# A change to a kernel

A Trainium2 kernel in raw Bass. Each change is traced through the code before it is run; then its result is given, and at the end why.

## The inputs

From the reference program:

~~~python
kernel_name = 'mk_seq_preln_d2_jaxref_r8_6b8b0d'
~~~

The reference program's inputs, by name, type and shape:

~~~text
L0_attn_x: float32 [4, 512, 128]
L0_attn_Wd_q_w: float32 [128, 64]
L0_attn_Wd_q_b: float32 [64]
L0_attn_Wu_q_w: float32 [64, 128]
L0_attn_Wu_q_b: float32 [128]
L0_attn_Wq_r_w: float32 [64, 128]
L0_attn_Wq_r_b: float32 [128]
L0_attn_Wk_r_w: float32 [128, 128]
L0_attn_Wk_r_b: float32 [128]
L0_attn_Wd_kv_w: float32 [128, 64]
L0_attn_Wd_kv_b: float32 [64]
L0_attn_Wu_k_w: float32 [64, 128]
L0_attn_Wu_k_b: float32 [128]
L0_attn_Wu_v_w: float32 [64, 128]
L0_attn_Wu_v_b: float32 [128]
L0_attn_Wo_w: float32 [128, 128]
L0_attn_Wo_b: float32 [128]
L0_ffn_Wqkv: float32 [6, 128, 3072]
L0_ffn_q_scale: float32 [6, 64]
L0_ffn_k_scale: float32 [6, 64]
L0_ffn_Wo: float32 [6, 1024, 128]
L0_ffn_ln_g: float32 [6, 128]
L0_ffn_ln_b: float32 [6, 128]
L0_ffn_W1: float32 [6, 128, 682]
L0_ffn_b1: float32 [6, 682]
L0_ffn_W2: float32 [6, 341, 128]
L0_ffn_b2: float32 [6, 128]
L1_attn_wq: float32 [128, 128]
L1_attn_bq: float32 [128]
L1_attn_wk: float32 [128, 128]
L1_attn_bk: float32 [128]
L1_attn_wv: float32 [128, 128]
L1_attn_bv: float32 [128]
L1_attn_wo: float32 [128, 128]
L1_attn_bo: float32 [128]
L1_ffn_gate_w: float32 [16, 128]
L1_ffn_w1: float32 [16, 128, 512]
L1_ffn_w2: float32 [16, 512, 128]
~~~

## The kernel

This version passes the check below. Parts that the changes do not touch are left out, as marked.

~~~python
from contextlib import ExitStack
import concourse.bass as bass
from concourse import mybir
import numpy as np
F32 = mybir.dt.float32
BF16 = mybir.dt.bfloat16
U32 = mybir.dt.uint32
I32 = mybir.dt.int32
ALU = mybir.AluOpType
ACT = mybir.ActivationFunctionType
AX = mybir.AxisListType
P = 128
BATCH, SEQ = 4, 512
TILES = SEQ // P
# ... lines 15 to 25 left out
DEPTH, LH, LD, WIN = 6, 16, 64, 32
PAIRS = LH // 2
INNER = LH * LD
# ... lines 29 to 36 left out
class Chain:
    def __init__(self, eng, sem, start):
        self.eng, self.sem, self.value = eng, sem, start
    def link(self, ins):
        ins.then_inc(self.sem, 1)
        self.value = self.value + 1
        self.eng.wait_ge(self.sem, self.value)
def build(nc, I, out):
    with ExitStack() as ctx:
        def sb(name, shape, dt=F32):
            return ctx.enter_context(nc.sbuf_tensor(name, shape, dt))
        def sem(name):
            return ctx.enter_context(nc.semaphore(name))
        bank = ctx.enter_context(nc.psum_tensor("bank", [P, 8, 512], F32))
        xT = sb("xT", [P, BATCH, SEQ])
        zT = sb("zT", [P, BATCH, SEQ])
# ... lines 53 to 60 left out
        rotC = sb("rotC", [P, TILES, 2 * LD])
        rotS = sb("rotS", [P, TILES, 2 * LD])
# ... lines 63 to 77 left out
        wqkv = sb("wqkv", [P, 3 * INNER])
        wol = sb("wol", [P, PAIRS, P])
        w1 = sb("w1", [P, 2 * FF])
        w2 = sb("w2", [P, 3, P])
        lb = sb("lb", [P, 10])
        qks = sb("qks", [P, 2, LD])
        rotCl = sb("rotCl", [P, TILES, 2 * LD])
        rotSl = sb("rotSl", [P, TILES, 2 * LD])
        xc = sb("xc", [P, SEQ])
        sqn = sb("sqn", [P, SEQ])
# ... lines 88 to 95 stand in the diff
        vD = vbuf[:, :].rearrange("p (w c r d) -> p w c r d", w=4, c=PAIRS, r=2)
        v2 = vbuf[:, :].rearrange("p (b w t) -> p b w t", b=2, w=4)
        big = sb("big", [P, 4, 2048])
        rotA, qn, sq, rotB = (big[:, j, :] for j in range(4))
        sc = sb("sc", [P, 4, 1024])
        mask_f = sc[:, 0, 0:768]
        oTl = sb("oTl", [P, PAIRS, SEQ])
# ... lines 103 to 108 stand in the diff
        qf, kf = gates[:, 2, :], hT[:, 2, :]
        parts = big[:, 0, :].bitcast(BF16).rearrange("p (a t) -> p a t", t=SEQ)
        nmp = big[:, 1, 0:512].rearrange("p (q c) -> p q c", c=P)
# ... lines 112 to 116 left out
        qst = oTl[:, :, :].bitcast(BF16).rearrange("p a (r t) -> p a r t", r=2)
        kst = vbuf[:, 0:2048].bitcast(BF16).rearrange("p (a t) -> p a t", t=SEQ)
# ... lines 119 to 138 left out
        ld_x, ld_c, ld_w = sem("ld_x"), sem("ld_c"), sem("ld_w")
        init, zeros_set, settled, masks_set = sem("init"), sem("zeros_set"), sem("settled"), sem("masks_set")
        x_tr, x_in = sem("x_tr"), sem("x_in")
        ln_mean, ln_c, ln_sq, ln_var, ln_r, ln_i, ln_out = (
            sem(n) for n in ("ln_mean", "ln_c", "ln_sq", "ln_var", "ln_r", "ln_i", "ln_out"))
        step_done = sem("step_done")
        a_lat, a_latc, a_q, a_k, a_v, a_vc = (sem(n) for n in ("a_lat", "a_latc", "a_q", "a_k", "a_v", "a_vc"))
        a_qf, a_kf, a_ch, a_ch1, a_rc = sem("a_qf"), sem("a_kf"), sem("a_ch"), sem("a_ch1"), sem("a_rc")
        a_sk, a_sq, a_ke, a_qe, a_qo, a_nm, a_tc, a_sm, a_me, a_mo = (
            sem(n) for n in ("a_sk", "a_sq", "a_ke", "a_qe", "a_qo", "a_nm", "a_tc", "a_sm", "a_me", "a_mo"))
        x_sum = sem("x_sum")
# ... lines 150 to 156 stand in the diff
        l_ra, l_yq, l_yk, l_tr, l_trc, l_s, l_e, l_p = (
            sem(n) for n in ("l_ra", "l_yq", "l_yk", "l_tr", "l_trc", "l_s", "l_e", "l_p"))
        l_pt, l_ptc, l_pv, l_on, l_ot, l_oc, l_wo, l_res, l_xf, l_fn = (
            sem(n) for n in ("l_pt", "l_ptc", "l_pv", "l_on", "l_ot", "l_oc", "l_wo", "l_res", "l_xf", "l_fn"))
        f_h, f_g, f_hd, f_y = sem("f_h"), sem("f_g"), sem("f_hd"), sem("f_y")
        m_lg, m_sh, m_ex, m_oh, m_cum, m_ch, m_idx = (
            sem(n) for n in ("m_lg", "m_sh", "m_ex", "m_oh", "m_cum", "m_ch", "m_idx"))
        m_tk, m_tkc, m_zero, m_sc, m_xd = (sem(n) for n in ("m_tk", "m_tkc", "m_zero", "m_sc", "m_xd"))
        m_w, m_yo = [[sem(f"{n}{j}") for j in range(2)] for n in ("m_w", "m_yo")]
        m_d, m_dc, m_h, m_hc, m_y, m_yc, m_g = (
            sem(n) for n in ("m_d", "m_dc", "m_h", "m_hc", "m_y", "m_yc", "m_g"))
        m_xo, m_fin, m_out = sem("m_xo"), sem("m_fin"), sem("m_out")
        block = ctx.enter_context(nc.Block())
        def settle(eng):
            eng.sem_inc(settled, 1)
        def ln_mean_of(pe, src, b0):
            pe.matmul(bank[:, b0, :], mean_w[:, :], src, start=True, stop=True).then_inc(ln_mean, 1)
        def ln_var_of(pe, k, b1):
            pe.wait_ge(ln_sq, k + 1)
            pe.matmul(bank[:, b1, :], mean_w[:, :], sqn[:, :], start=True, stop=True).then_inc(ln_var, 1)
        def ln_tensor(pe, k, src, b0, b1):
            ln_mean_of(pe, src, b0)
            ln_var_of(pe, k, b1)
        def ln_centre(dve, k, src, b0):
            dve.wait_ge(ln_mean, k + 1)
            dve.tensor_tensor(xc[:, :], src, bank[:, b0, :], ALU.subtract).then_inc(ln_c, 1)
        def ln_scale(dve, k, dst):
            dve.wait_ge(ln_r, k + 1)
            dve.reciprocal(sqn[:, :], rstd[:, :]).then_inc(ln_i, 1)
            dve.wait_ge(ln_i, k + 1)
            dve.tensor_tensor(dst, xc[:, :], sqn[:, :], ALU.mult).then_inc(ln_out, 1)
# ... lines 188 to 198 stand in the diff
            (packed_q[:, :, :], I["c_selq"]), (packed_k[:, :, :], I["c_selk"]), (packed_m[:, :], I["c_selm"]), (rotC[:, :, :], I["c_rotC"]), (rotS[:, :, :], I["c_rotS"]),
            (mask_f[:, 0:256], I["c_maskw"]), (mask_f[:, 256:768], I["c_maskr"]), (moe_c[:, :, :], I["c_moe"]),
            (upper[:, :], I["c_upper"]),
        ]
        def col(name):
            return I[name].rearrange("(p o) -> p o", o=1)
        gw = sb("gw", [P, NE])
        weight_loads = [
            (wdq[:, :], I["L0_attn_Wd_q_w"]), (wdkv[:, :], I["L0_attn_Wd_kv_w"]),
            (wuq[:, :], I["L0_attn_Wu_q_w"]), (wuk[:, :], I["L0_attn_Wu_k_w"]), (wuv[:, :], I["L0_attn_Wu_v_w"]),
            (wqr[:, 0, :], I["L0_attn_Wq_r_w"]), (wqr[:, 1, :], I["wqr_swapped"]),
# ... lines 210 to 220 left out
            (bias[:, 14:15], col("L1_attn_bv")), (bias[:, 15:16], col("L1_attn_bo")),
            (gw[:, :], I["gate_t"]),
        ]
# ... lines 224 to 230 stand in the diff
            sp.dma_start(big[:, 0, :].rearrange("p (a d) -> p a d", d=P), xrows).then_inc(ld_x, 16)
            for dst, src in const_loads + weight_loads:
                sp.dma_start(dst, src).then_inc(ld_c, 16)
            sp.wait_ge(zeros_set, 1)
            for j in range(5):
                sp.dma_start(disp[j * 512:(j + 1) * 512, :].rearrange("(p r) d -> p (r d)", r=4),
# ... lines 237 to 252 stand in the diff
                if not first:
                    sp.wait_ge(step_done, l * BATCH + LAYER0 + 1)
                sp.dma_start(w1[:, :], I["L0_ffn_W1"][l, :, :]).then_inc(ld_f, 16)
                sp.dma_start(w2[:, 0:2, :], I["L0_ffn_W2"][l, 0:256, :].rearrange("(a p) d -> p a d", p=P)).then_inc(ld_f, 16)
                sp.dma_start(w2[0:FCH[2][1], 2, :], I["L0_ffn_W2"][l, 256:FF, :]).then_inc(ld_f, 16)
                for j, name in enumerate(("L0_ffn_ln_g", "L0_ffn_ln_b", "L0_ffn_b2")):
                    sp.dma_start(lb[:, j:j + 1], I[name][l, :].rearrange("(p o) -> p o", o=1)).then_inc(ld_f, 16)
                for j in range(6):
                    c0, n = FCH[j % 3]
                    c0 += FF * (j // 3)
                    sp.dma_start(lb[0:n, 3 + j:4 + j], I["L0_ffn_b1"][l, c0:c0 + n].rearrange("(p o) -> p o", o=1)).then_inc(ld_f, 16)
# ... lines 264 to 266 left out
            sp.wait_ge(step_done, ATT1 + 1)
            for e in range(NE):
                if e >= 2:
                    sp.wait_ge(m_h, e - 1)
                    sp.wait_ge(m_y, e - 1)
                sp.dma_start(ew1[:, e % 2, :], I["L1_ffn_w1"][e]).then_inc(m_w[e % 2], 16)
                sp.dma_start(ew2[:, e % 2, :, :], I["L1_ffn_w2"][e].rearrange("(f p) d -> p f d", p=P)).then_inc(m_w[e % 2], 16)
            sp.wait_ge(m_fin, 4)
            sp.dma_start(out.rearrange("a (c p) d -> p (a c) d", p=P), fin).then_inc(m_out, 16)
            sp.wait_ge(m_out, 16)
# ... lines 277 to 284 stand in the diff
            def clear():
                pool.memset(nmp, 0.0).then_inc(a_clr, 1)
                pool.memset(va[:, :, :, AD + 1:], 0.0).then_inc(a_clr, 1)
                pool.memset(va[:, :, :, AD:AD + 1], 1.0).then_inc(a_clr, 1)
            clear()
            pool.wait_ge(step_done, LAYER0 + 1)
            pool.memset(vbuf[:, :], 0.0).then_inc(zeros_set, 1)
            pool.sem_inc(l_trs, 1)
            with pool.Fori(0, DEPTH) as l:
                pool.wait_ge(l_tab, l * 3 + 3)
# ... lines 295 to 335 left out
        def _(pe):
# ... lines 337 to 451 left out
                    pe.matmul(bank[:, 5, :], wo[:, a, :], oT, start=True, stop=True).then_inc(a_wo, 1)
            attention(0)
            with pe.Fori(0, BATCH) as b:
# ... lines 455 to 506 stand in the diff
                    settle(pe)
                    for a in range(2):
# ... lines 509 to 513 left out
                    settle(pe)
                    for c in range(PAIRS):
# ... lines 516 to 527 left out
                def weigh(i):
                    T = it * TILES + i
                    pe.wait_ge(l_vc, 8 * T + 8)
                    pe.wait_ge(l_ptc, T + 1)
                    pe.wait_ge(l_e, T + 1)
                    settle(pe)
                    for c in range(PAIRS):
                        for w in range(4):
                            m = pe.matmul(bank[32 * w:32 * w + 32, 4 + c // 4, (c % 4) * P:(c % 4 + 1) * P],
                                          sc[:, 3, c * P + w * WIN:c * P + (w + 1) * WIN], vD[:, w, c, :, :],
                                          start=True, stop=True, tile_position=(0, 32 * w))
                    m.then_inc(l_pv, 1)
# ... lines 540 to 587 stand in the diff
                    c0, n = FCH[j]
                    pe.matmul(bank[0:n, 2 * j, :], w1[:, FF + c0:FF + c0 + n], xn[:, :], start=True, stop=True).then_inc(f_h, 1)
                    pe.matmul(bank[0:n, 2 * j + 1, :], w1[:, c0:c0 + n], xn[:, :], start=True, stop=True).then_inc(f_h, 1)
            def ffn_in_last(it):
                c0, n = FCH[2]
                pe.wait_ge(f_hd, 3 * it + 1)
                pe.matmul(bank[0:n, 0, :], w1[:, FF + c0:FF + c0 + n], xn[:, :], start=True, stop=True).then_inc(f_h, 1)
# ... lines 595 to 621 stand in the diff
                k = MOE0 + b
                pe.wait_ge(step_done, k + 1)
                ln_tensor(pe, k, xT[:, b, :], 0, 1)
            pe.wait_ge(step_done, MOE0 + BATCH + 1)
            zf = zT[:, :, :].rearrange("p b t -> p (b t)")
# ... lines 627 to 633 left out
            pe.wait_ge(zeros_set, 4)
# ... lines 635 to 672 left out
        def _(act):
# ... lines 674 to 714 left out
            for b in range(BATCH):
                act.wait_ge(x_tr, b + 1)
                act.activation(xT[:, b, :], bank[:, b, :], ACT.Copy).then_inc(x_in, 1)
            act.wait_ge(ld_c, LOADED)
            act.wait_ge(init, 5)
            attention(0)
# ... lines 721 to 774 stand in the diff
            def shift_half(it, b):
                act.wait_ge(l_res, it + 1)
                settle(act)
                act.activation(xf[0:64, :], zT[0:64, b, :], ACT.Copy).then_inc(l_xf, 1)
            def gate(it, j):
# ... lines 780 to 799 stand in the diff
                ln_scalar(act, MOE0 + b, 1)
            act.wait_ge(m_tk, 1)
            for q in range(4):
                act.activation(xtok[:, 4 * q:4 * q + 4, :], bank[:, 3 + q, :].rearrange("p (a d) -> p a d", d=P), ACT.Copy).then_inc(m_tkc, 1)
# ... lines 804 to 818 left out
        def _(dve):
            NEWTON = 2 + 3 * 3
            def inverse_root(ch, out, s):
                u = small[:, 5, :]
                ch.link(dve.tensor_scalar(s, s, 1e-24, None, ALU.max))
                ch.link(dve.tensor_scalar(out.bitcast(I32), s.bitcast(I32), -0.5, float(0x5F3759DF), ALU.mult, ALU.add))
                for _ in range(3):
                    ch.link(dve.scalar_tensor_tensor(out=u, in0=s, scalar=-0.5, in1=out, op0=ALU.mult, op1=ALU.mult))
                    ch.link(dve.tensor_tensor(u, u, out, ALU.mult))
                    ch.link(dve.scalar_tensor_tensor(out=out, in0=u, scalar=1.5, in1=out, op0=ALU.add, op1=ALU.mult))
            def attention(a):
                base = ATT1 if a else 0
                with dve.Fori(0, BATCH) as b:
# ... lines 832 to 896 left out
                    dve.scalar_tensor_tensor(out=xT[:, b, :], in0=bank[:, 5, :], scalar=bias[:, 9 + 6 * a:10 + 6 * a],
                                             in1=xT[:, b, :], op0=ALU.add, op1=ALU.add).then_inc(step_done, 1)
# ... lines 899 to 902 left out
            dve.wait_ge(init, 5)
            dve.wait_ge(masks_set, 2)
            dve.memset(tick[:, :], 0.0).then_inc(step_done, 1)
            attention(0)
            with dve.Fori(0, BATCH) as b:
                k = SEED + b
                dve.wait_ge(step_done, k + 1)
                ln_vector(dve, k, xT[:, b, :], zT[:, b, :], 0, 1)
                dve.wait_ge(ln_out, k + 1)
# ... lines 912 to 1001 stand in the diff
                dve.tensor_scalar(xn[:, :], sqn[:, :], lb[:, 0:1], lb[:, 1:2], ALU.mult, ALU.add).then_inc(l_fn, 1)
            def hidden(it, j):
                n = FCH[j][1]
                dve.wait_ge(f_h, 6 * it + 2 * j + 2)
                dve.wait_ge(f_g, 3 * it + j + 1)
                dve.scalar_tensor_tensor(out=hT[0:n, j, :], in0=bank[0:n, 2 * (j % 2) + 1, :], scalar=lb[0:n, 3 + j:4 + j],
# ... lines 1008 to 1041 stand in the diff
            dve.wait_ge(x_sum, BATCH)
            attention(1)
            with dve.Fori(0, BATCH) as b:
                k = MOE0 + b
                dve.wait_ge(step_done, k + 1)
                ln_vector(dve, k, xT[:, b, :], zT[:, b, :], 0, 1)
                dve.wait_ge(ln_out, k + 1)
                dve.memset(tick[:, :], 0.0).then_inc(step_done, 1)
# ... lines 1050 to 1095 left out
            for q in range(4):
                dve.wait_ge(m_xo, q + 1)
                dve.wait_ge(m_g, 16 * NT)
                for i in range(4 * q, 4 * q + 4):
                    last = dve.scalar_tensor_tensor(out=fin[:, i, :], in0=gat[:, i, :], scalar=wgt[:, i:i + 1],
# ... lines 1101 to 1189 left out
~~~

## The check

Each version is built for the chip and then run in the instruction-level simulator with its race detector on. The run must end, and the outputs must be finite and agree with the reference within bounds. A version can fail by a data race, a semaphore race, a deadlock, NaN or inf, wrong values, a read of memory that it has not written, or a refusal by the build. The simulator fills memory that was never written with NaN and refuses most reads of bytes that still belong to an earlier tile.

## Change 1, to the kernel above

~~~diff
--- before.py
+++ after.py
@@ -88,8 +88,7 @@
         xn = xc
         tick = sb("tick", [P, 1])
         eps = sb("eps", [P, 1])
-        xs = sb("xs", [P, WIN + SEQ])
-        xf = sb("xf", [P, SEQ])
+        xs = sb("xs", [P, 2, WIN + SEQ])
         kD = sb("kD", [P, 2, PAIRS, 2, WIN + P])
         qT = sb("qT", [P, 2, PAIRS, P])
         vbuf = sb("vbuf", [P, 4096])
@@ -103,6 +102,7 @@
         small = sb("small", [P, 8, 32])
         gates = sb("gates", [P, 3, SEQ])
         rstd = gates[:, 2, :]
+        xf = gates[:, 0, :]
         hT = sb("hT", [P, 3, SEQ])
         cq, ckv = hT[0:64, 0, :], hT[0:64, 1, :]
         tA, tB = gates[:, 0, :], gates[:, 1, :]
@@ -150,7 +150,7 @@
         a_clr, a_s, a_mx, a_t, a_st, a_p, a_pv, a_oc, a_ob = (
             sem(n) for n in ("a_clr", "a_s", "a_mx", "a_t", "a_st", "a_p", "a_pv", "a_oc", "a_ob"))
         a_on, a_ot, a_otc, a_wo = sem("a_on"), sem("a_ot"), sem("a_otc"), sem("a_wo")
-        ld_qkv, ld_f = sem("ld_qkv"), sem("ld_f")
+        ld_s, ld_qk, ld_v, ld_f = sem("ld_s"), sem("ld_qk"), sem("ld_v"), sem("ld_f")
         l_chr, l_chs, l_tab, l_kh, l_trs = sem("l_chr"), sem("l_chs"), sem("l_tab"), sem("l_kh"), sem("l_trs")
         l_xs, l_qk, l_v, l_sq, l_vc, l_qn, l_rb = (
             sem(n) for n in ("l_xs", "l_qk", "l_v", "l_sq", "l_vc", "l_qn", "l_rb"))
@@ -188,11 +188,15 @@
         def ln_vector(dve, k, src, dst, b0, b1):
             ln_centre(dve, k, src, b0)
             ln_scale(dve, k, dst)
-        def ln_scalar(act, k, b1):
+        def ln_squares(act, k):
             act.wait_ge(ln_c, k + 1)
             act.activation(sqn[:, :], xc[:, :], ACT.Square).then_inc(ln_sq, 1)
+        def ln_root(act, k, b1):
             act.wait_ge(ln_var, k + 1)
             act.activation(rstd[:, :], bank[:, b1, :], ACT.Sqrt, bias=eps[:, 0:1]).then_inc(ln_r, 1)
+        def ln_scalar(act, k, b1):
+            ln_squares(act, k)
+            ln_root(act, k, b1)
         const_loads = [
             (mean_w[:, :], I["c_mean"]), (ropeC[:, :, :], I["c_ropeC"]), (ropeS[:, :, :], I["c_ropeS"]),
             (onesrow[:, :], I["c_onesrow"]),
@@ -224,7 +228,7 @@
         xrows = I["L0_attn_x"].rearrange("a (c p) d -> p (a c) d", p=P)
         LOADED = 16 * (len(const_loads) + len(weight_loads))
         SEED, LAYER0, ATT1, MOE0 = BATCH, 2 * BATCH, (2 + DEPTH) * BATCH, (3 + DEPTH) * BATCH
-        LDQ, LDF = 3 * 16, 13 * 16
+        LDF = 13 * 16
         @block.sync
         def _(sp):
             sp.dma_start(ident[:, :], I["c_ident"]).then_inc(ld_x, 16)
@@ -237,16 +241,18 @@
                              oTl[:, 0, :]).then_inc(m_zero, 16)
             def load_layer(l, first):
                 if not first:
-                    sp.wait_ge(l_v, l * (4 * TILES * BATCH))
-                    settle(sp)
-                    sp.wait_ge(l_qk, l * (TILES * BATCH))
-                    settle(sp)
-                sp.dma_start(wqkv[:, :], I["L0_ffn_Wqkv"][l, :, :]).then_inc(ld_qkv, 16)
-                if not first:
                     sp.wait_ge(l_tab, l * 3)
                     settle(sp)
                 for j, name in enumerate(("L0_ffn_q_scale", "L0_ffn_k_scale")):
-                    sp.dma_start(qks[:, j, :], I[name][l, :].rearrange("(o d) -> o d", o=1).broadcast_to([P, LD])).then_inc(ld_qkv, 16)
+                    sp.dma_start(qks[:, j, :], I[name][l, :].rearrange("(o d) -> o d", o=1).broadcast_to([P, LD])).then_inc(ld_s, 16)
+                if not first:
+                    sp.wait_ge(l_qk, l * (TILES * BATCH))
+                    settle(sp)
+                sp.dma_start(wqkv[:, 0:2 * INNER], I["L0_ffn_Wqkv"][l, :, 0:2 * INNER]).then_inc(ld_qk, 16)
+                if not first:
+                    sp.wait_ge(l_v, l * (4 * TILES * BATCH))
+                    settle(sp)
+                sp.dma_start(wqkv[:, 2 * INNER:], I["L0_ffn_Wqkv"][l, :, 2 * INNER:]).then_inc(ld_v, 16)
                 if not first:
                     sp.wait_ge(l_wo, l * BATCH)
                 sp.dma_start(wol[:, :, :], I["L0_ffn_Wo"][l, :, :].rearrange("(a p) d -> p a d", p=P)).then_inc(ld_f, 16)
@@ -277,8 +283,8 @@
         @block.gpsimd
         def _(pool):
             pool.memset(oTl[:, :, :], 0.0).then_inc(zeros_set, 1)
-            pool.memset(xs[:, 0:WIN + 1], 0.0).then_inc(init, 1)
-            pool.memset(xf[:, 0:1], 0.0).then_inc(init, 1)
+            pool.memset(xs[:, 0, 0:WIN + 1], 0.0).then_inc(init, 1)
+            pool.memset(xs[:, 1, 0:WIN + 1], 0.0).then_inc(init, 1)
             pool.memset(kD[:, 0, :, :, :], 0.0).then_inc(init, 1)
             pool.memset(kD[:, 1, :, :, :], 0.0).then_inc(init, 1)
             pool.memset(eps[:, :], EPS).then_inc(init, 1)
@@ -455,52 +461,65 @@
                 k = SEED + b
                 pe.wait_ge(step_done, k + 1)
                 ln_tensor(pe, k, xT[:, b, :], 0, 1)
-            def tiles(l, b, tail):
+            def project_qk(it, b, i, tail):
+                T = it * TILES + i
+                x = xs[:, (b + i // TILES) % 2, :]
+                if i == TILES:
+                    pe.wait_ge(l_xs, 2 * it + 4)
+                    if b == BATCH - 1:
+                        pe.wait_ge(ld_qk, it * 4 + 20)
+                if not (b == 0 and i == 0):
+                    pe.wait_ge(l_qn, T)
+                if tail and i == 2:
+                    pe.wait_ge(l_res, it)
+                if tail and i == 3:
+                    pe.wait_ge(ln_r, LAYER0 + it)
+                if tail and i >= 4:
+                    pe.wait_ge(f_hd, 3 * it + i - 5)
+                s = WIN + (i % TILES) * P
+                for c in range(4):
+                    m = pe.matmul(bank[:, c, :], x[:, s:s + P],
+                                  wqkv[:, c * 512:(c + 1) * 512], start=True, stop=True)
+                m.then_inc(l_qk, 1)
+            def project_v(it, b, i, tail):
+                T = it * TILES + i
+                x = xs[:, (b + i // TILES) % 2, :]
+                wv = wqkv[:, 2 * INNER:].rearrange("p (a r d) -> p r a d", r=2, d=LD)
+                if i == TILES and b == BATCH - 1:
+                    pe.wait_ge(ld_v, it * 4 + 20)
+                if i >= 1:
+                    pe.wait_ge(l_ptc, T)
+                for w in range(4):
+                    if tail and w == 1 and i == 1:
+                        pe.wait_ge(ln_c, LAYER0 + it)
+                    if tail and w == 1 and i == TILES:
+                        pe.wait_ge(step_done, LAYER0 + it + 1)
+                    if w >= 2:
+                        pe.wait_ge(l_vc, 8 * T + 2 * (w - 1))
+                    s = (i % TILES) * P + w * WIN
+                    for r in range(2):
+                        m = pe.matmul(bank[64 * r:64 * r + 64, 6 + w % 2, :], x[:, s:s + 2 * WIN],
+                                      wv[:, r, :, :], start=True, stop=True)
+                    m.then_inc(l_v, 1)
+            def tiles(l, b, tail, follow):
                 it = l * BATCH + b
-                def project_qk(i):
+                def turn_qk(i):
                     T = it * TILES + i
                     if i >= 1 or tail:
-                        pe.wait_ge(l_qn, T)
-                    if tail and i == 3:
-                        pe.wait_ge(f_hd, 3 * it - 1)
-                    for c in range(4):
-                        m = pe.matmul(bank[:, c, :], xs[:, WIN + i * P:WIN + (i + 1) * P],
-                                      wqkv[:, c * 512:(c + 1) * 512], start=True, stop=True)
-                    m.then_inc(l_qk, 1)
-                def project_v(i):
-                    T = it * TILES + i
-                    wv = wqkv[:, 2 * INNER:].rearrange("p (a r d) -> p r a d", r=2, d=LD)
-                    if i >= 1:
-                        pe.wait_ge(l_ptc, T)
-                    for w in range(4):
-                        if w >= 2:
-                            pe.wait_ge(l_vc, 8 * T + 2 * (w - 1))
-                        s = i * P + w * WIN
-                        for r in range(2):
-                            m = pe.matmul(bank[64 * r:64 * r + 64, 6 + w % 2, :], xs[:, s:s + 2 * WIN],
-                                          wv[:, r, :, :], start=True, stop=True)
-                        m.then_inc(l_v, 1)
-                def turn_qk(i):
-                    T = it * TILES + i
-                    if i >= 1:
                         pe.wait_ge(l_on, T)
-                    elif tail:
-                        pe.wait_ge(ln_r, LAYER0 + it)
-                        pe.wait_ge(ln_c, LAYER0 + it)
                     pe.wait_ge(l_yq, T + 1)
                     for c in range(PAIRS):
                         t = pe.transpose(bank[:, 4 + c // 4, (c % 4) * P:(c % 4 + 1) * P], rotB[:, c * P:(c + 1) * P], ident[:, :])
                     t.then_inc(l_tr, 1)
-                    if i >= 1:
+                    if i >= 1 or tail:
                         pe.wait_ge(l_oc, T)
                     else:
-                        pe.wait_ge(l_vc, 8 * T + 8)
+                        pe.wait_ge(l_vc, 8)
                     pe.wait_ge(l_yk, T + 1)
                     for c in range(PAIRS):
                         t = pe.transpose(bank[:, 6 + c // 4, (c % 4) * P:(c % 4 + 1) * P],
                                          rotB[:, INNER + c * P:INNER + (c + 1) * P], ident[:, :])
-                    t.then_inc(l_tr, 1)
-                    pe.sem_inc(l_trs, 1)
+                    t.then_inc(l_trs, 1)
                 def scores(i):
                     T = it * TILES + i
                     pe.wait_ge(l_trc, 3 * T + 1)
@@ -540,48 +559,43 @@
                 def turn_o(i):
                     T = it * TILES + i
                     pe.wait_ge(l_on, T + 1)
-                    if i + 1 < TILES:
+                    if i + 1 < TILES or follow:
                         pe.wait_ge(l_vc, 8 * T + 16)
                     else:
                         pe.wait_ge(l_ptc, T + 1)
+                        pe.wait_ge(step_done, LAYER0 + it + 1)
                     for c in range(PAIRS):
                         t = pe.transpose(bank[:, 6 + c // 4, (c % 4) * P:(c % 4 + 1) * P], sc[:, 2, c * P:(c + 1) * P], ident[:, :])
                     t.then_inc(l_ot, 1)
-                pe.wait_ge(l_xs, 2 * it + 2)
-                if tail:
-                    pe.wait_ge(step_done, LAYER0 + it)
-                project_qk(0)
-                if tail:
-                    project_out(it - 1)
-                project_v(0)
-                if tail:
-                    ffn_mean(it - 1)
-                project_qk(1)
-                if tail:
-                    ffn_var(it - 1)
+                if tail and b == 1:
+                    pe.wait_ge(ld_f, (it - 1) * (LDF // BATCH) + LDF)
                 for i in range(TILES):
                     turn_qk(i)
-                    if tail and i >= 1:
-                        pe.wait_ge(l_qn, it * TILES + min(i + 2, TILES))
-                        (ffn_in, ffn_in_last, ffn_out)[i - 1](it - 1)
+                    if tail:
+                        pe.wait_ge(l_qn, it * TILES + (i + 2 if i + 1 < TILES or follow else TILES))
+                        (project_out, ffn_var, ffn_in, ffn_in_last)[i](it - 1)
                     scores(i)
-                    if i + 2 < TILES:
-                        project_qk(i + 2)
+                    if i + 2 < TILES or follow:
+                        project_qk(it, b, i + 2, tail)
                     turn_p(i)
                     weigh(i)
-                    if i + 1 < TILES:
-                        project_v(i + 1)
+                    if tail and i == 0:
+                        ffn_mean(it - 1)
+                    if tail and i == TILES - 1:
+                        ffn_out(it - 1)
+                    if i + 1 < TILES or follow:
+                        project_v(it, b, i + 1, tail)
                     turn_o(i)
             def project_out(it):
                 pe.wait_ge(l_oc, (it + 1) * TILES)
                 for c in range(PAIRS):
-                    m = pe.matmul(bank[:, 4, :], wol[:, c, :], oTl[:, c, :], start=(c == 0), stop=(c == PAIRS - 1))
+                    m = pe.matmul(bank[:, 0, :], wol[:, c, :], oTl[:, c, :], start=(c == 0), stop=(c == PAIRS - 1))
                 m.then_inc(l_wo, 1)
             def ffn_mean(it):
-                pe.wait_ge(l_xf, 2 * it + 2)
-                ln_mean_of(pe, xf[:, :], 5)
+                pe.wait_ge(l_xf, 3 * it + 3)
+                ln_mean_of(pe, xf, 7)
             def ffn_var(it):
-                ln_var_of(pe, LAYER0 + it, 4)
+                ln_var_of(pe, LAYER0 + it, 0)
             def ffn_in(it):
                 pe.wait_ge(l_fn, it + 1)
                 for j in range(2):
@@ -595,27 +609,33 @@
                 pe.matmul(bank[0:n, 1, :], w1[:, c0:c0 + n], xn[:, :], start=True, stop=True).then_inc(f_h, 1)
             def ffn_out(it):
                 for j in range(3):
-                    pe.wait_ge(f_hd, 3 * it + max(j, 1) + 1)
+                    pe.wait_ge(f_hd, 3 * it + j + 1)
                     n = FCH[j][1]
-                    m = pe.matmul(bank[:, 2, :], w2[0:n, j, :], hT[0:n, j, :], start=(j == 0), stop=(j == 2))
+                    m = pe.matmul(bank[:, 7, :], w2[0:n, j, :], hT[0:n, j, :], start=(j == 0), stop=(j == 2))
                 m.then_inc(f_y, 1)
-            with pe.Fori(0, DEPTH) as l:
-                pe.wait_ge(ld_qkv, l * LDQ + LDQ)
-                pe.wait_ge(zeros_set, 2)
-                pe.wait_ge(step_done, l * BATCH + LAYER0 + 1)
-                settle(pe)
-                tiles(l, 0, False)
-                pe.wait_ge(ld_f, l * LDF + LDF)
-                settle(pe)
-                with pe.Fori(1, BATCH) as b:
-                    tiles(l, b, True)
-                last = l * BATCH + BATCH - 1
-                project_out(last)
-                ffn_mean(last)
-                ffn_var(last)
-                ffn_in(last)
-                ffn_in_last(last)
-                ffn_out(last)
+            pe.wait_ge(ld_qk, 16)
+            pe.wait_ge(ld_v, 16)
+            pe.wait_ge(zeros_set, 2)
+            pe.wait_ge(step_done, LAYER0 + 1)
+            pe.wait_ge(l_xs, 2)
+            project_qk(0, 0, 0, False)
+            project_v(0, 0, 0, False)
+            project_qk(0, 0, 1, False)
+            tiles(0, 0, False, True)
+            with pe.Fori(0, DEPTH - 1) as l:
+                for b in range(1, BATCH):
+                    tiles(l, b, True, True)
+                tiles(l + 1, 0, True, True)
+            for b in range(1, BATCH):
+                tiles(DEPTH - 1, b, True, b + 1 < BATCH)
+            last = DEPTH * BATCH - 1
+            project_out(last)
+            ffn_mean(last)
+            ffn_var(last)
+            pe.wait_ge(ln_r, LAYER0 + last + 1)
+            ffn_in(last)
+            ffn_in_last(last)
+            ffn_out(last)
             pe.wait_ge(x_sum, BATCH)
             attention(1)
             with pe.Fori(0, BATCH) as b:
@@ -721,54 +741,57 @@
             with act.Fori(0, BATCH) as b:
                 act.wait_ge(step_done, SEED + b + 1)
                 ln_scalar(act, SEED + b, 1)
-            def tiles(l, b, tail):
+            def shifted(it, b):
+                act.activation(xs[0:64, b % 2, WIN:], zT[0:64, b, :], ACT.Copy).then_inc(l_xs, 1)
+            def squares(T):
+                act.wait_ge(l_qk, T + 1)
+                act.activation(sq, bank[:, 0:4, :].rearrange("p a t -> p (a t)"), ACT.Square).then_inc(l_sq, 1)
+            def values(T):
+                for w in range(4):
+                    act.wait_ge(l_v, 4 * T + w + 1)
+                    for r in range(2):
+                        act.activation(vD[64 * r:64 * r + 64, w, :, r, :],
+                                       bank[64 * r:64 * r + 64, 6 + w % 2, :].rearrange("p (c d) -> p c d", d=LD),
+                                       ACT.Copy).then_inc(l_vc, 1)
+            def tiles(l, b, tail, follow):
                 it = l * BATCH + b
-                if tail:
-                    act.wait_ge(l_v, 4 * TILES * it)
-                    settle(act)
-                act.activation(xs[0:64, WIN:], zT[0:64, b, :], ACT.Copy).then_inc(l_xs, 1)
-                def squares(i):
-                    T = it * TILES + i
-                    act.wait_ge(l_qk, T + 1)
-                    act.activation(sq, bank[:, 0:4, :].rearrange("p a t -> p (a t)"), ACT.Square).then_inc(l_sq, 1)
-                def values(i):
-                    T = it * TILES + i
-                    for w in range(4):
-                        act.wait_ge(l_v, 4 * T + w + 1)
-                        for r in range(2):
-                            act.activation(vD[64 * r:64 * r + 64, w, :, r, :],
-                                           bank[64 * r:64 * r + 64, 6 + w % 2, :].rearrange("p (c d) -> p c d", d=LD),
-                                           ACT.Copy).then_inc(l_vc, 1)
-                squares(0)
-                values(0)
-                if tail:
-                    shift_half(it - 1, b - 1)
-                    ln_scalar(act, LAYER0 + it - 1, 4)
-                squares(1)
                 for i in range(TILES):
                     T = it * TILES + i
-                    act.wait_ge(l_tr, 2 * T + 1)
+                    act.wait_ge(l_tr, T + 1)
                     act.activation(qT[:, i % 2, :, :], bank[:, 4:6, :].rearrange("p a (c t) -> p (a c) t", t=P), ACT.Copy).then_inc(l_trc, 1)
-                    act.wait_ge(l_tr, 2 * T + 2)
+                    act.wait_ge(l_trs, T + 2)
                     settle(act)
                     for r in range(2):
                         act.activation(kD[64 * r:64 * r + 64, i % 2, :, r, WIN:],
                                        bank[64 * r:64 * r + 64, 6:8, :].rearrange("p a (c t) -> p (a c) t", t=P), ACT.Copy).then_inc(l_trc, 1)
+                    if tail and i == 0:
+                        shift_half(it - 1, (b - 1) % BATCH)
                     if tail and i == 1:
+                        ln_root(act, LAYER0 + it - 1, 0)
+                    if tail and i == 2:
                         gate(it - 1, 0)
                         gate(it - 1, 1)
-                    if tail and i == 2:
+                    if tail and i == 3:
                         gate(it - 1, 2)
                     act.wait_ge(l_e, T + 1)
                     act.activation(sc[:, 1, :], sc[:, 0, :], ACT.Exp, scale=8.0).then_inc(l_p, 1)
                     act.wait_ge(l_pt, T + 1)
                     act.activation(sc[:, 3, :], bank[:, 6:8, :].rearrange("p a t -> p (a t)"), ACT.Copy).then_inc(l_ptc, 1)
-                    if i + 2 < TILES:
-                        squares(i + 2)
-                    if i + 1 < TILES:
+                    if i == 1 and follow:
+                        if tail:
+                            act.wait_ge(l_v, 4 * TILES * it)
+                            settle(act)
+                        act.wait_ge(step_done, LAYER0 + it + (0 if tail else 1))
+                        settle(act)
+                        shifted(it, (b + 1) % BATCH)
+                    if i + 2 < TILES or follow:
+                        squares(T + 2)
+                    if i + 1 < TILES or follow:
                         act.wait_ge(l_pv, T + 1)
                         settle(act)
-                        values(i + 1)
+                        values(T + 1)
+                    if tail and i == 0:
+                        ln_squares(act, LAYER0 + it - 1)
                     act.wait_ge(l_ot, T + 1)
                     act.activation(oTl[:, :, i * P:(i + 1) * P],
                                    bank[:, 6:8, :].rearrange("p a (c t) -> p (a c) t", t=P), ACT.Copy).then_inc(l_oc, 1)
@@ -780,20 +803,25 @@
                 n = FCH[j][1]
                 act.wait_ge(f_h, 6 * it + 2 * j + 1)
                 act.activation(gates[0:n, j, :], bank[0:n, 2 * (j % 2), :], ACT.Gelu, bias=lb[0:n, 6 + j:7 + j]).then_inc(f_g, 1)
-            with act.Fori(0, DEPTH) as l:
-                act.wait_ge(zeros_set, 2)
-                act.wait_ge(step_done, l * BATCH + LAYER0 + 1)
-                settle(act)
-                tiles(l, 0, False)
-                act.wait_ge(ld_f, l * LDF + LDF)
-                settle(act)
-                with act.Fori(1, BATCH) as b:
-                    tiles(l, b, True)
-                last = l * BATCH + BATCH - 1
-                shift_half(last, BATCH - 1)
-                ln_scalar(act, LAYER0 + last, 4)
-                for j in range(3):
-                    gate(last, j)
+            act.wait_ge(zeros_set, 2)
+            act.wait_ge(step_done, LAYER0 + 1)
+            shifted(0, 0)
+            squares(0)
+            values(0)
+            squares(1)
+            tiles(0, 0, False, True)
+            act.wait_ge(ld_f, LDF)
+            with act.Fori(0, DEPTH - 1) as l:
+                for b in range(1, BATCH):
+                    tiles(l, b, True, True)
+                tiles(l + 1, 0, True, True)
+            for b in range(1, BATCH):
+                tiles(DEPTH - 1, b, True, b + 1 < BATCH)
+            last = DEPTH * BATCH - 1
+            shift_half(last, BATCH - 1)
+            ln_scalar(act, LAYER0 + last, 0)
+            for j in range(3):
+                gate(last, j)
             attention(1)
             with act.Fori(0, BATCH) as b:
                 act.wait_ge(step_done, MOE0 + b + 1)
@@ -912,90 +940,101 @@
                 dve.memset(tick[:, :], 0.0).then_inc(step_done, 1)
             ss, nrm = small[:, 0, :], small[:, 1, :]
             mx, den, rden = small[:, 2, 0:LH], small[:, 3, 0:LH], small[:, 4, 0:LH]
-            def tiles(l, b, tail):
+            def norm(T):
+                ch = Chain(dve, l_chr, T * (NEWTON + 1))
+                dve.wait_ge(l_sq, T + 1)
+                ch.link(dve.tensor_reduce(ss, sq.rearrange("p (h d) -> p h d", d=LD), AX.X, ALU.add))
+                inverse_root(ch, nrm, ss)
+                dve.tensor_tensor(qn.rearrange("p (h d) -> p h d", d=LD),
+                                  bank[:, 0:4, :].rearrange("p a (h d) -> p (a h) d", d=LD),
+                                  nrm.unsqueeze(2).broadcast_to([P, 2 * LH, LD]), ALU.mult).then_inc(l_qn, 1)
+            def rotate_1(T, i):
+                dve.wait_ge(l_qn, T + 1)
+                if not (isinstance(T, int) and T == 0):
+                    dve.wait_ge(l_yk, T)
+                dve.tensor_tensor(rotA.rearrange("p (a h d) -> p a h d", a=2, h=LH), qn.rearrange("p (a h d) -> p a h d", a=2, h=LH),
+                                  rotCl[:, i, :].rearrange("p (a d) -> p a d", a=2).unsqueeze(2).broadcast_to([P, 2, LH, LD]),
+                                  ALU.mult).then_inc(l_ra, 1)
+            def rotate_2(T):
+                dve.wait_ge(l_ra, T + 1)
+                dve.wait_ge(l_rb, 2 * T + 2)
+                dve.tensor_tensor(rotB[:, 0:INNER], rotA[:, 0:INNER], rotB[:, 0:INNER], ALU.add).then_inc(l_yq, 1)
+            def softmax(T):
+                ch = Chain(dve, l_chs, T * 3)
+                dve.wait_ge(l_s, T + 1)
+                s3 = bank[:, 4:6, :].rearrange("p a (h j) -> p (a h) j", j=64)
+                ch.link(dve.tensor_reduce(mx, s3, AX.X, ALU.max))
+                dve.tensor_tensor(sc[:, 0, :].rearrange("p (h j) -> p h j", j=64), s3,
+                                  mx.unsqueeze(2).broadcast_to([P, LH, 64]), ALU.subtract).then_inc(l_e, 1)
+            def sums(T):
+                ch = Chain(dve, l_chs, T * 3 + 1)
+                dve.wait_ge(l_p, T + 1)
+                ch.link(dve.tensor_reduce(den, sc[:, 1, :].rearrange("p (h j) -> p h j", j=64), AX.X, ALU.add))
+                ch.link(dve.reciprocal(rden, den))
+            def normalise(T):
+                dve.wait_ge(l_pv, T + 1)
+                dve.tensor_tensor(sc[:, 2, :].rearrange("p (h d) -> p h d", d=LD),
+                                  bank[:, 4:6, :].rearrange("p a (h d) -> p (a h) d", d=LD),
+                                  rden.unsqueeze(2).broadcast_to([P, LH, LD]), ALU.mult).then_inc(l_on, 1)
+            def rotate(T, i):
+                norm(T)
+                rotate_1(T, i)
+            def shifted(b):
+                dve.tensor_copy(xs[64:P, b % 2, WIN + 1:], zT[64:P, b, 0:SEQ - 1]).then_inc(l_xs, 1)
+            def tables(k):
+                dve.wait_ge(ld_s, k)
+                h = LD // 2
+                qk2 = qks[:, :, :]
+                dve.tensor_tensor(rotCl[:, :, :].rearrange("p c (a d) -> p c a d", a=2), rotC[:, :, :].rearrange("p c (a d) -> p c a d", a=2),
+                                  qk2.unsqueeze(1).broadcast_to([P, TILES, 2, LD]), ALU.mult).then_inc(l_tab, 1)
+                for lo in range(2):
+                    o, s = (slice(0, h), slice(h, LD)) if lo == 0 else (slice(h, LD), slice(0, h))
+                    last = dve.tensor_tensor(rotSl[:, :, :].rearrange("p c (a d) -> p c a d", a=2)[:, :, :, o],
+                                             rotS[:, :, :].rearrange("p c (a d) -> p c a d", a=2)[:, :, :, o],
+                                             qk2[:, :, s].unsqueeze(1).broadcast_to([P, TILES, 2, h]), ALU.mult)
+                    last.then_inc(l_tab, 1)
+            def tiles(l, b, tail, follow):
                 it = l * BATCH + b
-                if tail:
-                    dve.wait_ge(l_v, 4 * TILES * it)
-                    settle(dve)
-                dve.tensor_copy(xs[64:P, WIN + 1:], zT[64:P, b, 0:SEQ - 1]).then_inc(l_xs, 1)
-                def norm(i):
+                for i in range(TILES):
                     T = it * TILES + i
-                    ch = Chain(dve, l_chr, T * (NEWTON + 1))
-                    dve.wait_ge(l_sq, T + 1)
-                    ch.link(dve.tensor_reduce(ss, sq.rearrange("p (h d) -> p h d", d=LD), AX.X, ALU.add))
-                    inverse_root(ch, nrm, ss)
-                    dve.tensor_tensor(qn.rearrange("p (h d) -> p h d", d=LD),
-                                      bank[:, 0:4, :].rearrange("p a (h d) -> p (a h) d", d=LD),
-                                      nrm.unsqueeze(2).broadcast_to([P, 2 * LH, LD]), ALU.mult).then_inc(l_qn, 1)
-                def rotate_1(i):
-                    T = it * TILES + i
-                    dve.wait_ge(l_qn, T + 1)
-                    if i >= 1 or tail:
-                        dve.wait_ge(l_yk, T)
-                    dve.tensor_tensor(rotA.rearrange("p (a h d) -> p a h d", a=2, h=LH), qn.rearrange("p (a h d) -> p a h d", a=2, h=LH),
-                                      rotCl[:, i, :].rearrange("p (a d) -> p a d", a=2).unsqueeze(2).broadcast_to([P, 2, LH, LD]),
-                                      ALU.mult).then_inc(l_ra, 1)
-                def rotate_2(i):
-                    T = it * TILES + i
-                    dve.wait_ge(l_ra, T + 1)
-                    dve.wait_ge(l_rb, 2 * T + 2)
-                    dve.tensor_tensor(rotB[:, 0:INNER], rotA[:, 0:INNER], rotB[:, 0:INNER], ALU.add).then_inc(l_yq, 1)
-                def softmax(i):
-                    T = it * TILES + i
-                    ch = Chain(dve, l_chs, T * 3)
-                    dve.wait_ge(l_s, T + 1)
-                    s3 = bank[:, 4:6, :].rearrange("p a (h j) -> p (a h) j", j=64)
-                    ch.link(dve.tensor_reduce(mx, s3, AX.X, ALU.max))
-                    dve.tensor_tensor(sc[:, 0, :].rearrange("p (h j) -> p h j", j=64), s3,
-                                      mx.unsqueeze(2).broadcast_to([P, LH, 64]), ALU.subtract).then_inc(l_e, 1)
-                def sums(i):
-                    T = it * TILES + i
-                    ch = Chain(dve, l_chs, T * 3 + 1)
-                    dve.wait_ge(l_p, T + 1)
-                    ch.link(dve.tensor_reduce(den, sc[:, 1, :].rearrange("p (h j) -> p h j", j=64), AX.X, ALU.add))
-                    ch.link(dve.reciprocal(rden, den))
-                def normalise(i):
-                    T = it * TILES + i
-                    dve.wait_ge(l_pv, T + 1)
-                    dve.tensor_tensor(sc[:, 2, :].rearrange("p (h d) -> p h d", d=LD),
-                                      bank[:, 4:6, :].rearrange("p a (h d) -> p (a h) d", d=LD),
-                                      rden.unsqueeze(2).broadcast_to([P, LH, LD]), ALU.mult).then_inc(l_on, 1)
-                def rotate(i):
-                    norm(i)
-                    if i == 0 and tail:
-                        residual(it - 1, b - 1)
-                    rotate_1(i)
-                rotate(0)
-                if tail:
-                    centre(it - 1)
-                rotate_2(0)
-                rotate(1)
-                for i in range(TILES):
-                    if tail and i == 1:
+                    if tail and i == 0:
+                        residual(it - 1, (b - 1) % BATCH)
+                    if tail and i == 2:
                         hidden(it - 1, 0)
                         hidden(it - 1, 1)
-                    if tail and i == 2:
+                    if tail and i == 3:
                         hidden(it - 1, 2)
-                    softmax(i)
+                    softmax(T)
+                    if tail and i == 1:
+                        scale_norm(it - 1)
+                    sums(T)
+                    if i + 1 < TILES or follow:
+                        rotate_2(T + 1)
+                    normalise(T)
                     if tail and i == 0:
-                        scale_norm(it - 1)
+                        centre(it - 1)
                     if tail and i == 3:
-                        ffn_end(it - 1, b - 1)
-                    sums(i)
-                    if i + 1 < TILES:
-                        rotate_2(i + 1)
-                    normalise(i)
-                    if i + 2 < TILES:
-                        rotate(i + 2)
+                        ffn_end(it - 1, (b - 1) % BATCH)
+                    if follow and i == 1:
+                        if tail:
+                            dve.wait_ge(l_v, 4 * TILES * it)
+                            settle(dve)
+                        shifted((b + 1) % BATCH)
+                    if follow and i == 2 and b == BATCH - 1:
+                        tables(l * 32 + 64)
+                        dve.wait_ge(l_tab, l * 3 + 6)
+                    if i + 2 < TILES or follow:
+                        rotate(T + 2, (i + 2) % TILES)
             def residual(it, b):
                 dve.wait_ge(l_wo, it + 1)
-                dve.tensor_tensor(zT[:, b, :], bank[:, 4, :], zT[:, b, :], ALU.add).then_inc(l_res, 1)
+                dve.tensor_tensor(zT[:, b, :], bank[:, 0, :], zT[:, b, :], ALU.add).then_inc(l_res, 1)
                 dve.wait_ge(l_res, it + 1)
                 settle(dve)
+                dve.memset(xf[64:P, 0:1], 0.0).then_inc(l_xf, 1)
                 dve.tensor_copy(xf[64:P, 1:], zT[64:P, b, 0:SEQ - 1]).then_inc(l_xf, 1)
             def centre(it):
-                dve.wait_ge(l_xf, 2 * it + 2)
-                ln_centre(dve, LAYER0 + it, xf[:, :], 5)
+                dve.wait_ge(l_xf, 3 * it + 3)
+                ln_centre(dve, LAYER0 + it, xf, 7)
             def scale_norm(it):
                 ln_scale(dve, LAYER0 + it, sqn[:, :])
                 dve.wait_ge(ln_out, LAYER0 + it + 1)
@@ -1008,34 +1047,30 @@
                                          in1=gates[0:n, j, :], op0=ALU.add, op1=ALU.mult).then_inc(f_hd, 1)
             def ffn_end(it, b):
                 dve.wait_ge(f_y, it + 1)
-                dve.scalar_tensor_tensor(out=zT[:, b, :], in0=bank[:, 2, :], scalar=lb[:, 2:3],
+                dve.scalar_tensor_tensor(out=zT[:, b, :], in0=bank[:, 7, :], scalar=lb[:, 2:3],
                                          in1=zT[:, b, :], op0=ALU.add, op1=ALU.add).then_inc(step_done, 1)
-            with dve.Fori(0, DEPTH) as l:
-                dve.wait_ge(ld_qkv, l * LDQ + LDQ)
-                dve.wait_ge(step_done, l * BATCH + LAYER0 + 1)
-                h = LD // 2
-                qk2 = qks[:, :, :]
-                dve.tensor_tensor(rotCl[:, :, :].rearrange("p c (a d) -> p c a d", a=2), rotC[:, :, :].rearrange("p c (a d) -> p c a d", a=2),
-                                  qk2.unsqueeze(1).broadcast_to([P, TILES, 2, LD]), ALU.mult).then_inc(l_tab, 1)
-                for lo in range(2):
-                    o, s = (slice(0, h), slice(h, LD)) if lo == 0 else (slice(h, LD), slice(0, h))
-                    dve.tensor_tensor(rotSl[:, :, :].rearrange("p c (a d) -> p c a d", a=2)[:, :, :, o],
-                                      rotS[:, :, :].rearrange("p c (a d) -> p c a d", a=2)[:, :, :, o],
-                                      qk2[:, :, s].unsqueeze(1).broadcast_to([P, TILES, 2, h]), ALU.mult).then_inc(l_tab, 1)
-                dve.wait_ge(l_tab, l * 3 + 3)
-                settle(dve)
-                tiles(l, 0, False)
-                dve.wait_ge(ld_f, l * LDF + LDF)
-                settle(dve)
-                with dve.Fori(1, BATCH) as b:
-                    tiles(l, b, True)
-                last = l * BATCH + BATCH - 1
-                residual(last, BATCH - 1)
-                centre(last)
-                scale_norm(last)
-                for j in range(3):
-                    hidden(last, j)
-                ffn_end(last, BATCH - 1)
+            dve.wait_ge(step_done, LAYER0 + 1)
+            tables(32)
+            dve.wait_ge(l_tab, 3)
+            shifted(0)
+            rotate(0, 0)
+            rotate_2(0)
+            rotate(1, 1)
+            tiles(0, 0, False, True)
+            dve.wait_ge(ld_f, LDF)
+            with dve.Fori(0, DEPTH - 1) as l:
+                for b in range(1, BATCH):
+                    tiles(l, b, True, True)
+                tiles(l + 1, 0, True, True)
+            for b in range(1, BATCH):
+                tiles(DEPTH - 1, b, True, b + 1 < BATCH)
+            last = DEPTH * BATCH - 1
+            residual(last, BATCH - 1)
+            centre(last)
+            scale_norm(last)
+            for j in range(3):
+                hidden(last, j)
+            ffn_end(last, BATCH - 1)
             with dve.Fori(0, BATCH) as b:
                 dve.wait_ge(step_done, ATT1 + 1)
                 dve.tensor_tensor(xT[:, b, :], xT[:, b, :], zT[:, b, :], ALU.add).then_inc(x_sum, 1)
~~~

### Trace

1. The hunks, in order:
- `xs` gains two slots and `xf` becomes `gates[:, 0, :]`.
- `ld_qkv` splits into `ld_s`, `ld_qk` and `ld_v`.
- `ln_scalar` splits into `ln_squares` and `ln_root`.
- `LDQ` goes, and `load_layer` is reordered.
- The Pool memsets cover both `xs` pads.
- PE: `follow` projects the next item's tiles. The FFN uses banks 0 to 3 and 7, and the k transposes signal `l_trs`.
- ACT and DVE follow the same pipeline. `l_xf` counts 3 per item, and `tables` moves into tile 2 of batch 3.

2. Space and init. `xs` grows by 544·4 = 2176 bytes and `xf` frees 2048, so growth is 128 bytes per partition. The five `init` increments remain, so `init >= 5` holds. Both pads `xs[:, j, 0:WIN+1]` are zeroed. ACT then writes `[0:64, WIN:]` and DVE `[64:P, WIN+1:]`, so every byte of each slot has a writer. `xf[64:P, 0:1]` is now overwritten by the gates, and `dve.memset(xf[64:P, 0:1], 0.0)` rewrites it for each item.

3. Load counts. `ld_s` is 32 per layer. `tables(l*32+64)` at l=0 waits for 64, which is layer 1; at l=4 it waits for 192, which is layer 5. `ld_qk` at b=3 is `it*4+20`: it=3 gives 32 and it=19 gives 96, both right for the next layer. `ld_v` is the same. `ld_f` at it=1 is 208 and at it=5 is 4·52+208 = 416, with 13 DMAs per layer.
Can SP stall in a cycle? For layer 1 it waits for `l_qk` 16, given at b=3, i=1; PE needs the weights at i=2. `l_v` 64 is given at i=2 and the weights are needed at i=3. Layer 1's `step_done` 13 comes in tiles(1,0), before b=3 needs layer 2. No cycle.

4. Are the `xs` slots safe? In tiles(it), item it+1 overwrites the slot of item it-1 after `l_v >= 16*it`, which covers every tile of item it-1. The Trainium skill's TensorE page states that matmuls complete in program order, so the earlier q/k reads are covered too. Slot parity for b=3 is (3+1)%2 = 0, matching batch 0. PE waits for `l_xs >= 2*it+4`, which needs both halves, since neither engine can reach its next shift before PE passes.
ACT's `zT` read needs item it-3, count LAYER0+it-1; it waits for LAYER0+it. DVE's own read is ordered through `l_v`: `project_v` for tile 4(it-1) waited for `step_done` LAYER0+it-1.

5. Banks 0 to 3, item it=1 with tail. At i=0 PE waits for `l_qn` 6, so norm of tile 5 has read the banks; `project_out` writes bank 0, and `project_qk` i=2 waits for `l_res` 1. At i=1, `l_qn` 7, `ffn_var` writes bank 0, and i+2=3 waits for `ln_r` LAYER0+1, given by `ln_root` for k=LAYER0. At i=2, `l_qn` 8, `ffn_in` fills 0 to 3; `project_qk` i=4 waits for `f_hd` 3+4-5 = 2, both hiddens. At i=3, `l_qn` 9, `ffn_in_last` uses 0 and 1; i=5 waits for `f_hd` 3. Without `follow` the i=3 wait is `l_qn` 4·it+4, the last norm. Closed.

6. Bank 7. `weigh` waits for `l_ptc` T+1 before `ffn_mean` or `ffn_out` writes it. `project_v` w=0 writes bank 6 only; at w=1 it waits for `ln_c` (i=1) or `step_done` LAYER0+it+1 (i=4). Without `follow`, `turn_o` waits for that same `step_done`. The next k transposes wait for `l_oc` T; that copy followed `turn_o`, which waited for `l_vc` 8T'+16 with T'=T-1, so tile T's values are out. Banks 4 and 5 wait for `l_on` T.

7. Does the new order deadlock? At i=0, PE `project_out` feeds DVE `residual`, which feeds ACT `shift_half`; PE goes on to scores, and DVE reaches `centre` after `normalise`. PE `ffn_mean` follows `weigh`. ACT `values(T+1)` needs PE w=1, which needs `ln_c`; DVE `centre` needs only `ln_mean` and `l_xf`. Then `ln_squares`, and PE `ffn_var` at i=1. ACT `ln_root` precedes Exp, and DVE softmax precedes `scale_norm`. At i=2, `gate(0)` and `gate(1)` precede the softmax hiddens. At i=3, `ffn_out` needs `f_hd` 3, given before softmax(3); `ffn_end` releases w=1. Each wait looks backward.

8. `gates[:, 0]` reuse. `centre` and the PE mean read `xf` before `gate(0)` overwrites it: the gate waits for `f_h`, PE for `l_fn`, after `centre`. The next item's `xf` copy on ACT waits for `l_res`, issued after `hidden` on DVE. Slot 2 as `rstd` is read by `ln_scale` before `gate(2)`. `xn`, which is `xc`, is rewritten by the next `centre` only after `hidden(2)` had `f_h`. `l_xf` totals 3·it+3 need all three increments.

9. `tables` overwrites `rotCl`/`rotSl` at b=3, i=2. `rotate_2(T+1)` for tile 3 has just waited for `l_ra` and `l_rb`, so `rotate_1`'s `rotCl` read on DVE and Pool's `rotSl` read of the last old tile are over. `dve.wait_ge(l_tab, l*3+6)` guards the new reads, and Pool waits for `l_tab` l·3+3 on its own pass.
`norm(T+2)` overwrites `qn` after the same `l_rb` wait. The chain start T·12 matches 1+11 links.

10. `l_trs`: Pool gives 1 and each k transpose 1, so ACT's `T+2` at T=0 needs both. The increment now rides on the matmul, which the Trainium skill's PSUM page names as the completion signal; before, it was a `sem_inc`. `l_tr` is now one per tile, `T+1` on ACT. Pool's tile body is among lines left out, so its waits on these counts cannot be read.

11. Final item. `project_out(23)` waits for `l_oc` 96, `ffn_out` of item 22 waited for its hiddens, and `ffn_in` follows `ln_r`. `step_done` then reaches ATT1+1 = 33. Shutdown counts match.

12. The riskiest new access is PE's projection of the next item into bank 7 beside the FFN result, closed by `pe.wait_ge(step_done, LAYER0 + it + 1)` at w=1. No fault follows from the printed lines. The remaining doubt is Pool's hidden order, which must run into the next item early; if that failed it would be a hang. The forecast is a pass.

Verdict before the run: it passes the check (chance of passing: 77 in 100).

### Result

The version passed the check.

## Why change 1 passed

A near version failed with a data race:

~~~text
RaceCondition: Single-core race (core 0)
WRITE(big) without proper synchronization with prior op READ(big) which is PE instruction #1647, but this WRITE is only synchronized with PE instructions through #1646.
Prior Instruction I-1530 :  PE Matmult wait:S[l_yq]>=4 out=[dt.float32@bank_set+2048:[[4096, 128], [1, 128]]] in=[dt.float32@ident_set:[[128, 128], [1, 128]], dt.float32@big_set+6144:[[8192, 128], [1, 128]]] start_tensor_calc=True stop_tensor_calc=True is_transpose=True tile_size=(128, 128) tile_position=(0, 0) 
[cut]
~~~

From that version to this one:

~~~diff
--- before.py
+++ after.py
@@ -520,6 +520,5 @@
                         t = pe.transpose(bank[:, 6 + c // 4, (c % 4) * P:(c % 4 + 1) * P],
                                          rotB[:, INNER + c * P:INNER + (c + 1) * P], ident[:, :])
-                    t.then_inc(l_tr, 1)
-                    pe.sem_inc(l_trs, 1)
+                    t.then_inc(l_trs, 1)
                 def scores(i):
                     T = it * TILES + i
@@ -565,4 +564,5 @@
                     else:
                         pe.wait_ge(l_ptc, T + 1)
+                        pe.wait_ge(step_done, LAYER0 + it + 1)
                     for c in range(PAIRS):
                         t = pe.transpose(bank[:, 6 + c // 4, (c % 4) * P:(c % 4 + 1) * P], sc[:, 2, c * P:(c + 1) * P], ident[:, :])
@@ -758,7 +758,7 @@
                 for i in range(TILES):
                     T = it * TILES + i
-                    act.wait_ge(l_tr, 2 * T + 1)
+                    act.wait_ge(l_tr, T + 1)
                     act.activation(qT[:, i % 2, :, :], bank[:, 4:6, :].rearrange("p a (c t) -> p (a c) t", t=P), ACT.Copy).then_inc(l_trc, 1)
-                    act.wait_ge(l_tr, 2 * T + 2)
+                    act.wait_ge(l_trs, T + 2)
                     settle(act)
                     for r in range(2):
~~~

The easiest place to break is the reuse of `rotB` across an item boundary. `project_qk` for tile 4 now runs at i=2, before `turn_qk(3)`. In the old kernel it followed all of tile 3's transposes. Its completion count `l_qk`, passed on through `norm`, therefore covered those reads; that cover is now gone.

What remains is `l_trs`, whose wait before the write is not in the printed lines and must be among Pool's left-out ones. This version has `t.then_inc(l_trs, 1)` on the last k transpose. Matmuls complete in program order, so this covers the q transposes as well.

The near version had `pe.sem_inc(l_trs, 1)`. The PSUM skill page says a sequencer-only increment waits for dispatch, not completion. The message names a q transpose with `S[l_yq]>=4`, which is tile 3. It reads `big_set+6144`, column 0 of `rotB`, and the write is ordered only through the PE instruction before it. The writer is cut off, but it is likely Pool's write for tile 4.

The old kernel passed with the same `sem_inc`. The near run reports tile 3 and no earlier tile. What covers tiles inside an item is likely in left-out Pool lines.

ACT's `l_tr` wait becomes `T + 1`, and the k copy waits for `l_trs` at `T + 2`, because Pool adds one at the start. The remaining added line, the `step_done` wait in `turn_o`, stands in the branch without `follow`. It runs only in the last item, so it has no part in a fault at tile 3.

The rule comes from the skill page, and the message agrees.

On a chip. No chip run of this version is shown, and a pass in the simulator leaves that open.

The trace in hindsight. The forecast was right. Step 10 decided it: the increment "now rides on the matmul", and the initial Pool count makes `T+2` right. The trace did not say why this began to matter: tile 4's projection moved ahead of tile 3's transposes, so `l_qk` stopped covering the reads of `rotB`. Step 12 instead ranked bank 7 as the riskiest access. Steps 9, 10 and 12 rest partly on Pool's left-out body. The pass settles, for the simulator, the doubt about a hang from "Pool's hidden order".

To carry over. When a pipelining change moves a PE projection ahead of the previous tile's transposes, check which completion-attached increment still covers the transposes' reads; a trailing `sem_inc`, with no wait for the transposes and no drain before it, does not.
